# A change to a kernel

A Trainium2 kernel in raw Bass. Each change is traced through the code before it is run; then its result is given, and at the end why.

## The inputs

From the reference program:

~~~python
kernel_name = 'mk_cond_seq_d2_seqx_r4_b43e31'
~~~

The reference program's inputs, by name, type and shape:

~~~text
x: float32 [32, 256, 256]
cond_1024: float32 [32, 256]
L0_cond_w_norm1: float32 [256]
L0_cond_t1_w1: float32 [256, 256]
L0_cond_t1_b1: float32 [256]
L0_cond_t1_w2: float32 [256, 512]
L0_cond_t1_b2: float32 [512]
L0_cond_w_norm2: float32 [256]
L0_cond_t2_w1: float32 [256, 256]
L0_cond_t2_b1: float32 [256]
L0_cond_t2_w2: float32 [256, 512]
L0_cond_t2_b2: float32 [512]
L0_cond_wq: float32 [256, 256]
L0_cond_bq: float32 [256]
L0_cond_wk: float32 [256, 256]
L0_cond_bk: float32 [256]
L0_cond_wv: float32 [256, 256]
L0_cond_bv: float32 [256]
L0_cond_wo: float32 [256, 256]
L0_cond_bo: float32 [256]
L0_cond_w_gate: float32 [256, 1024]
L0_cond_w_up: float32 [256, 1024]
L0_cond_w_down: float32 [1024, 256]
L1_cond_ln_g: float32 [256]
L1_cond_ln_b: float32 [256]
L1_cond_Wg: float32 [256, 256]
L1_cond_bg: float32 [256]
L1_cond_Wb: float32 [256, 256]
L1_cond_bb: float32 [256]
L1_cond_Wqkv: float32 [768, 256]
L1_cond_bqkv: float32 [768]
L1_cond_Wp: float32 [256, 256]
L1_cond_bp: float32 [256]
L1_cond_W1: float32 [1024, 256]
L1_cond_b1: float32 [1024]
L1_cond_W2: float32 [256, 1024]
L1_cond_b2: float32 [256]
~~~

## The kernel

This version passes the check below. Parts that the changes do not touch are left out, as marked.

~~~python
from contextlib import ExitStack
import numpy as np
import concourse.bass as bass
from concourse import mybir
ALU = mybir.AluOpType
ACT = mybir.ActivationFunctionType
AX_X = mybir.AxisListType.X
F32 = mybir.dt.float32
F32R = mybir.dt.float32r
P = 128
B = 32
S = 256
D = 256
H = 16
HD = D // H
FF = 1024
KT = D // P
TT = S // P
FT = FF // P
PAIRS = FT // 2
# ... lines 21 to 23 left out
WCOLS = KT * 1024
EPS = 1e-5
RING = 3
FIRST_LOOPED, LAST_LOOPED = 3, 30
# ... lines 28 to 50 left out
class Events:
    def __init__(self, sem, layer):
# ... lines 53 to 55 left out
        self.gs_loaded = sem(f"gs_loaded{layer}")
        self.stack0 = sem(f"stack0{layer}")
        self.stack1 = sem(f"stack1{layer}")
        self.rows0 = sem(f"rows0{layer}")
        self.rows1 = sem(f"rows1{layer}")
        self.swapped = sem(f"swapped{layer}")
        self.s_made = sem(f"s_made{layer}")
        self.maxed = sem(f"maxed{layer}")
        self.t_made = sem(f"t_made{layer}")
        self.exped = sem(f"exped{layer}")
        self.pv_made = sem(f"pv_made{layer}")
        self.o_taken = sem(f"o_taken{layer}")
        self.o_turned = sem(f"o_turned{layer}")
        self.o_normed = sem(f"o_normed{layer}")
        self.a_turned = sem(f"a_turned{layer}")
        self.a_high = sem(f"a_high{layer}")
        self.a_low = sem(f"a_low{layer}")
        self.out_made = sem(f"out_made{layer}")
        self.res_added = sem(f"res_added{layer}")
        self.msA = sem(f"msA{layer}")
        self.rstdA = sem(f"rstdA{layer}")
        self.scaledA = sem(f"scaledA{layer}")
        self.turnedA = sem(f"turnedA{layer}")
        self.affineA = sem(f"affineA{layer}")
        self.highA = sem(f"highA{layer}")
        self.lowA = sem(f"lowA{layer}")
        self.msB = sem(f"msB{layer}")
        self.rstdB = sem(f"rstdB{layer}")
        self.scaledB = sem(f"scaledB{layer}")
        self.turnedB = sem(f"turnedB{layer}")
        self.affineB = sem(f"affineB{layer}")
        self.highB = sem(f"highB{layer}")
        self.lowB = sem(f"lowB{layer}")
        self.qk_made = sem(f"qk_made{layer}")
        self.qk_biased = sem(f"qk_biased{layer}")
        self.coss = sem(f"coss{layer}")
        self.sins = sem(f"sins{layer}")
        self.roped = sem(f"roped{layer}")
        self.qk_high = sem(f"qk_high{layer}")
        self.qk_low = sem(f"qk_low{layer}")
        self.v_made = sem(f"v_made{layer}")
        self.v_taken = sem(f"v_taken{layer}")
        self.m_turned = sem(f"m_turned{layer}")
        self.m_taken = sem(f"m_taken{layer}")
        self.gate_made = sem(f"gate_made{layer}")
        self.up_made = sem(f"up_made{layer}")
        self.gelued = sem(f"gelued{layer}")
        self.multed = sem(f"multed{layer}")
# ... lines 104 to 110 stand in the diff
        self.finished = sem(f"finished{layer}")
        self.link = sem(f"link{layer}")
def build_program(nc, x, w_all, w_small, vecs, condT, rows, tables, out):
    mid = nc.dram_tensor("mid", (B, S, D), F32, kind="Internal").ap()
    gs_rows = nc.dram_tensor("gs_rows", (B, 2 * D), F32, kind="Internal").ap()
    with ExitStack() as ctx:
        def sb(name, shape, dt=F32):
            return ctx.enter_context(nc.sbuf_tensor(name, shape, dt))
        def sem(name):
            return ctx.enter_context(nc.semaphore(name))
        wh = [sb(f"wh{c}", [P, WCOLS], F32R) for c in range(4)]
        wl = [sb(f"wl{c}", [P, WCOLS], F32R) for c in range(4)]
# ... lines 123 to 129 left out
        hid_h = sb("hid_h", [P, FT, S], F32R)
        hid_l = sb("hid_l", [P, FT, S], F32R)
        probs = sb("probs", [P, 2, TT, 4, S])
        val = sb("val", [P, RING, TT, H, HD + 1])
        rope = sb("rope", [P, 2, S])
        x_in = sb("x_in", [P, TT, D])
        x_res = sb("x_res", [P, TT, D])
        x_mid = sb("x_mid", [P, TT, D])
        x_ffn = sb("x_ffn", [P, TT, D])
        xn = sb("xn", [P, TT, D])
        nf = sb("nf", [P, KT, S])
        nah, nal = sb("nah", [P, KT, S], F32R), sb("nal", [P, KT, S], F32R)
        nbh, nbl = sb("nbh", [P, KT, S], F32R), sb("nbl", [P, KT, S], F32R)
        qk = sb("qk", [P, KT, 2, S])
        qk_sw = sb("qk_sw", [P, 2, S])
        qk_hl = sb("qk_hl", [P, KT, 4, S], F32R)
        gated = sb("gated", [P, 2, 2, S])
        oT = sb("oT", [P, 4, S])
# ... lines 148 to 154 left out
        attn = xn
        xnA = [x_in, qk_sw]
# ... lines 157 to 164 left out
        mxT = sb("mxT", [8, 2, S], F32R)
        st6 = [sb("st6a", [P, TT, 6]), sb("st6b", [P, TT, 6])]
        mv = [sb("mva", [P, TT, 2]), sb("mvb", [P, TT, 2])]
        ms = [sb("msa", [P, TT]), sb("msb", [P, TT])]
        rstd = [sb("rstda", [P, TT]), sb("rstdb", [P, TT])]
        mhalf = sb("mhalf", [P, TT])
        zero = sb("zero", [P, TT])
# ... lines 172 to 177 stand in the diff
        vectors_in = sem("vectors_in")
        staged = [sem(f"chunk{c}_in") for c in range(4)]
# ... lines 180 to 195 left out
        ev = [Events(sem, 0), Events(sem, 1)]
        def at(b):
            return slice(b, b + 1) if isinstance(b, int) else bass.ds(b, 1)
        def act_of(b):
            return not isinstance(b, int) or 0 <= b < B
        def wait(eng, s, b, per, c):
            if isinstance(b, int):
                if b >= B:
                    b, c = B - 1, per
                if b * per + c > 0:
                    eng.wait_ge(s, b * per + c)
            elif per == 1:
                eng.wait_ge(s, b + c)
            else:
# ... lines 210 to 227 stand in the diff
            uses = USES[L]
            u = [x[0] for x in uses].index(name)
            return d_bank[(m * len(uses) + u) % 3]
        def wait_dense(eng, L, i, name):
            uses = USES[L]
            n = len(uses)
            u = [x[0] for x in uses].index(name)
            for back in range(1, 2 * n):
                k = u - 3 * back
                it, slot = k // n, k % n
# ... lines 238 to 244 stand in the diff
                wait(eng, s, b, per, c)
                return
# ... lines 247 to 253 stand in the diff
                    step(r + j, (FIRST_LOOPED + j) % RING)
            for i in range(LAST_LOOPED, last_iteration(L) + 1):
                step(i, i % RING)
        block = ctx.enter_context(nc.Block())
# ... lines 258 to 269 stand in the diff
            pe.wait_ge(consts, 3)
            pe.wait_ge(vectors_in, 16 * 5)
            for net in range(2):
                for m in range(KT):
                    for k in range(KT):
                        last = mm(bank[0][:, (net * 2 + m) * B:(net * 2 + m + 1) * B],
# ... lines 276 to 306 left out
            for L in range(2):
                n = ev[L]
                ah, al = wh[0], wl[0]
# ... lines 310 to 348 left out
                def o_turn(i, m, b, tt):
                    o = dense(L, i, m, f"o{tt}")
                    wait(pe, n.o_taken, b, 4, 4)
                    wait_dense(pe, L, i, f"o{tt}")
                    for g in range(4):
                        last = turn(o[:, g * P:(g + 1) * P], oT[:, g, tt * P:(tt + 1) * P])
                    last.then_inc(n.o_turned, 1)
                def x_turn(i, m, b, name, src, ready, per, made):
# ... lines 357 to 363 left out
                def project_qk(i, m, b, t):
# ... lines 365 to 374 left out
                def project_v(i, m, b):
# ... lines 376 to 382 left out
                def project_out(i, m, b):
# ... lines 384 to 387 left out
                    for tt in range(TT):
# ... lines 389 to 391 left out
                        last = mm(o[:, tt * D:(tt + 1) * D], ones_r[:, :], obias[:, L, :], start=False, stop=True,
                                  skip_group_check=True)
                    last.then_inc(n.out_made, 1)
                def max_turn(i, m, b, half):
# ... lines 396 to 402 left out
                def ffn_in(i, m, b, name, w_h, w_l, p, made):
                    o = dense(L, i, m, name)
                    if name == "G0":
                        wait(pe, n.highB, b, 1, 1)
                        wait(pe, n.lowB, b, 1, 1)
                    wait_dense(pe, L, i, name)
                    for f in range(2):
                        c = (2 * p + f) * P
# ... lines 411 to 427 stand in the diff
                        if act_of(i):
                            scores(i, r_s, h)
                        if act_of(i - 1):
# ... lines 431 to 469 stand in the diff
            V = nc.vector
# ... lines 471 to 534 left out
            for L in range(2):
# ... lines 536 to 550 left out
                def stats(b, which, src, made):
# ... lines 552 to 570 left out
                def scale_x(b, which, src, dst, ready, done):
# ... lines 572 to 579 left out
                def halves(b, hi, lo, ready, high, low, used):
                    wait(dve, ready, b, 2, 2)
                    used()
                    V.tensor_copy(hi[:, :, :], nf[:, :, :]).then_inc(high, 1)
                    wait(dve, high, b, 1, 1)
                    V.tensor_tensor(lo[:, :, :], nf[:, :, :], hi[:, :, :].bitcast(F32), ALU.subtract).then_inc(low, 1)
                def norm_o(i, m, b, tt):
# ... lines 587 to 598 left out
                def attn_low(i, m, b):
                    o = dense(L, i, m, "oT")
                    wait(dve, n.a_high, b, 1, 1)
                    wait(dve, n.out_made, b - 1, 1, 1)
                    V.tensor_tensor(atl[:, :, :], o[:, :].rearrange("p (t n) -> p t n", t=KT), ath[:, :, :].bitcast(F32),
                                    ALU.subtract).then_inc(n.a_low, 1)
                def add_res(i, m, b):
# ... lines 606 to 608 left out
                    if L == 0:
                        wait(dve, n.ffn_copied, b - 1, 1, 1)
                    else:
                        wait(dve, n.shifted, b - 1, 1, 1)
                    V.tensor_tensor(x_mid[:, :, :], o[:, :].rearrange("p (t n) -> p t n", t=TT), x_res[:, :, :],
                                    ALU.add).then_inc(n.res_added, 1)
                    wait(dve, n.res_added, b, 1, 1)
                def times_cos(b, t):
                    wait(dve, n.qk_biased, b, 4, 2 * t + 2)
                    wait(dve, n.swapped, b, 128, 64 * t + 64)
                    V.tensor_tensor(qk[:, t, :, :], qk[:, t, :, :], rope[:, 0:1, :].broadcast_to([P, 2, S]),
# ... lines 620 to 637 stand in the diff
                    wait(dve, n.up_made, b, 4, p + 1)
                    V.tensor_tensor(gated[:, p % 2, :, :], gated[:, p % 2, :, :], o[:, :].rearrange("p (t n) -> p t n", t=2),
                                    ALU.mult).then_inc(n.multed, 1)
                def hid_lower(b, p):
                    wait(dve, n.h_high, b, 4, p + 1)
                    V.tensor_tensor(hid_l[:, 2 * p:2 * p + 2, :], gated[:, p % 2, :, :], hid_h[:, 2 * p:2 * p + 2, :].bitcast(F32),
                                    ALU.subtract).then_inc(n.h_low, 1)
                def scale_row(b):
                    wait(dve, n.scaledB, b, 2, 2)
                    wait(dve, n.gs_loaded, b, 16, 16)
# ... lines 648 to 706 stand in the diff
            A = nc.scalar.activation
# ... lines 708 to 719 left out
            for L in range(2):
# ... lines 721 to 733 left out
                def affine(i, m, b, name, which, made, done, free):
                    o = dense(L, i, m, name)
                    wait(act, made, b, 1, 1)
                    free()
                    for t in range(KT):
                        A(nf[:, t, :], o[:, t * S:(t + 1) * S], ACT.Identity, scale=mod[:, which, t, at(b)],
                          bias=mod[:, which + 1, t, at(b)]).then_inc(done, 1)
                def attn_high(i, m, b):
                    o = dense(L, i, m, "oT")
                    wait(act, n.a_turned, b, 1, 1)
                    wait(act, n.out_made, b - 1, 1, 1)
                    A(ath[:, :, :], o[:, :].rearrange("p (t n) -> p t n", t=KT), ACT.Copy).then_inc(n.a_high, 1)
# ... lines 746 to 756 stand in the diff
                          bias=vec[:, c:c + 1]).then_inc(n.qk_biased, 1)
                def qk_higher(b, t):
                    if L == 0:
                        wait(act, n.roped, b, 2, t + 1)
                    else:
                        wait(act, n.qk_biased, b, 4, 2 * t + 2)
                    wait(act, n.stack0 if t == 0 else n.stack1, b - 1, 96, 96)
                    A(qk_hl[:, t, 1:3, :], qk[:, t, :, :], ACT.Copy).then_inc(n.qk_high, 1)
                def take_m(i, m, b, half):
                    o = dense(L, i, m, "m" + "AB"[half])
                    wait(act, n.m_turned, b, 2, half + 1)
                    wait(act, n.rows0 if half == 0 else n.rows1, b - 1, 32, 32)
                    A(mxT[:, half, :], o[0:8, 0:S], ACT.Copy).then_inc(n.m_taken, 1)
                def take_v(i, m, b, r):
                    o = dense(L, i, m, "V")
                    wait(act, n.v_made, b, 1, 1)
                    wait(act, n.pv_made, b - RING, 4, 4)
                    A(val[:, r, :, :, 0:HD], o[:, :].rearrange("p (t h c) -> p t h c", t=TT, h=H),
                      ACT.Copy).then_inc(n.v_taken, 1)
                def gelu(i, m, b, p):
# ... lines 777 to 832 stand in the diff
            G = nc.gpsimd
            G.memset(ident[:, :], 0.0).then_inc(consts, 1)
            pool.wait_ge(consts, 2)
            G.affine_select(out=ident[:, :], in_=ident[:, :], compare_op=ALU.not_equal, fill=1.0, base=0,
                            pattern=[[-1, P]], channel_multiplier=1).then_inc(consts, 1)
            pool.wait_ge(presets, 2)
            for L in range(2):
                n = ev[L]
                def root(b, which, made, done, used, per):
                    wait(pool, made, b, 6, 6)
                    wait(pool, used, b - 1, per, per)
                    G.tensor_tensor(rstd[which][:, :], ms[which][:, :], mhalf[:, :], ALU.pow).then_inc(done, 1)
# ... lines 845 to 854 stand in the diff
                            wait(pool, n.gs_loaded, i - 2, 16, 16)
                            wait(pool, n.scaledB, i - 2, 2, 2)
                            wait(pool, n.stored, i - 3, 16, 16)
                            G.tensor_tensor(x_outs[1], x_mid[:, :, :], gs[:, 1:2, :].broadcast_to([P, TT, D]),
                                            ALU.add).then_inc(n.shifted, 1)
                            wait(pool, n.shifted, i - 2, 1, 1)
                            wait(pool, n.scaled_row, i - 2, 1, 1)
                            G.tensor_tensor(x_outs[1], x_outs[1], x_ffn[:, :, :], ALU.add).then_inc(n.finished, 1)
                    if L == 0:
# ... lines 864 to 869 stand in the diff
                            G.tensor_tensor(x_ffn[:, :, :], x_mid[:, :, :], zero[:, :].unsqueeze(2).broadcast_to([P, TT, D]),
                                            ALU.add).then_inc(n.ffn_copied, 1)
                run(pool, L, step)
        @block.sync
        def _(sp):
            for dst, src in ((vec[:, :], vecs), (cond[:, :, :], condT), (small[:, :, :], w_small), (bo_row, rows),
                             (rope[:, :, :], tables)):
                sp.dma_start(dst, src).then_inc(vectors_in, 16)
# ... lines 878 to 883 left out
            for L in range(2):
# ... lines 885 to 889 left out
                def load_x(b):
                    wait(sp, n.turnedA if L == 0 else n.scaledA, b - 1, 1 if L == 0 else 2, 1 if L == 0 else 2)
                    sp.dma_start(x_in[:, :, :], tokens(src, b)).then_inc(n.x_loaded, 16)
                def load_res(b):
                    wait(sp, n.res_added, b - 1, 1, 1)
                    sp.dma_start(x_res[:, :, :], tokens(src, b)).then_inc(n.res_loaded, 16)
                def load_gs(b):
                    wait(sp, n.finished, b - 1, 1, 1)
                    sp.dma_start(gs.rearrange("p a n -> p (a n)"),
                                 gs_rows[at(b), :].partition_broadcast(P)).then_inc(n.gs_loaded, 16)
# ... lines 900 to 906 stand in the diff
                    wait(sp, n.t_made, b - RING, H, H)
                    for par in range(2):
                        for piece, js in enumerate((slice(1, 3), slice(1, 4, 2), slice(0, 3, 2))):
                            p0 = 64 * par + HD * piece
                            sp.dma_start(stack[p0:p0 + HD, r, HALF * t:HALF * (t + 1), :, :].bitcast(F32),
                                         qk_hl[64 * par:64 * par + 64, t, js, :].bitcast(F32))\
                              .then_inc(n.stack0 if t == 0 else n.stack1, 16)
                def max_rows(b, r, half):
                    wait(sp, n.m_taken, b, 2, half + 1)
                    for par in range(2):
                        p0 = 64 * par + ROWS
                        sp.dma_start(stack[p0:p0 + 1, r, HALF * half:HALF * (half + 1), 0, :].bitcast(F32),
# ... lines 919 to 959 stand in the diff
                    for r in range(RING):
                        for par in range(2):
# ... lines 962 to 972 stand in the diff
def kernel(**inputs):
# ... lines 974 to 983 left out
    q1, k1, v1 = (qkv[:, :, j].reshape(D, D).T for j in range(3))
# ... lines 985 to 1021 left out
~~~

## The check

Each version is built for the chip and then run in the instruction-level simulator with its race detector on. The run must end, and the outputs must be finite and agree with the reference within bounds. A version can fail by a data race, a semaphore race, a deadlock, NaN or inf, wrong values, a read of memory that it has not written, or a refusal by the build. The simulator fills memory that was never written with NaN and refuses most reads of bytes that still belong to an earlier tile. The race detector takes semaphore waits and drains, with what follows from them, as order. Queue order serves between TensorE's matmuls and transposes, except in the row-tile case below; on another engine it does not order a compute instruction's write after an earlier compute instruction's read, whatever the distance. It also counts as data races, when nothing orders them, two engines on one PSUM bank and 32-partition quadrant, reads included; two matmuls from different row tiles of one tiling mode into one bank and quadrant; and two Pool instructions in which different Q7 cores both read or both write the same 16 partitions, the cores being counted from each operand's start partition. A wait on an engine's compute instruction covers its earlier compute instructions. Most reads of SBUF or PSUM bytes last written under another tensor's name are refused, padding included.

## Change 1, to the kernel above

~~~diff
--- before.py
+++ after.py
@@ -104,7 +104,8 @@
         self.h_high = sem(f"h_high{layer}")
         self.h_low = sem(f"h_low{layer}")
         self.down_made = sem(f"down_made{layer}")
-        self.ffn_added = sem(f"ffn_added{layer}")
+        self.ffn_added0 = sem(f"ffn_added0{layer}")
+        self.ffn_added1 = sem(f"ffn_added1{layer}")
         self.ffn_copied = sem(f"ffn_copied{layer}")
         self.shifted = sem(f"shifted{layer}")
         self.scaled_row = sem(f"scaled_row{layer}")
@@ -172,6 +173,7 @@
         turn_mark = sb("turn_mark", [P, 1])
         rc = sb("rc", [P, TT, H])
         x_outs = [x_ffn, gated[:, 1]]
+        swaps = [qk_sw[:, :, :], gated[:, 1]]
         gs = gated[:, 0]
         bank = [ctx.enter_context(nc.psum_tensor(f"bank{k}", [P, 512], F32)) for k in range(8)]
         s_bank, t_bank, o_bank, d_bank = bank[0:2], bank[2:4], bank[4], bank[5:8]
@@ -210,18 +212,19 @@
                 eng.wait_ge(s, b * per + c)
         def ring_uses(L):
             n = ev[L]
-            uses = [("o0", -2, n.o_normed, 2, 1), ("o1", -2, n.o_normed, 2, 2), ("TA", 1, n.affineA, 2, 2),
-                    ("oT", -2, n.a_low, 1, 1), ("q0", 1, n.qk_biased, 4, 2), ("out", -2, n.res_added, 1, 1),
-                    ("q1", 1, n.qk_biased, 4, 4)]
             if L == 0:
-                uses += [("TB", -2, n.affineB, 2, 2), ("dn", -3, n.ffn_added, 1, 1)]
-            uses += [("mA", 0, n.m_taken, 2, 1), ("V", 1, n.v_taken, 1, 1)]
-            if L == 0:
-                uses += [("G0", -2, n.gelued, 4, 1), ("U0", -2, n.multed, 4, 1)]
-            uses += [("mB", 0, n.m_taken, 2, 2)]
-            if L == 0:
-                for p in range(1, PAIRS):
-                    uses += [(f"G{p}", -2, n.gelued, 4, p + 1), (f"U{p}", -2, n.multed, 4, p + 1)]
+                uses = [("out", -2, n.res_added, 1, 1), ("d0", -3, n.ffn_added0, 1, 1), ("q0", 1, n.qk_biased, 4, 2),
+                        ("q1", 1, n.qk_biased, 4, 4), ("TB", -2, n.affineB, 2, 2), ("d1", -3, n.ffn_added1, 1, 1),
+                        ("mA", 0, n.m_taken, 2, 1), ("V", 1, n.v_taken, 1, 1), ("TA", 2, n.affineA, 2, 2),
+                        ("G0", -2, n.gelued, 4, 1), ("U0", -2, n.multed, 4, 1), ("mB", 0, n.m_taken, 2, 2),
+                        ("G1", -2, n.gelued, 4, 2), ("U1", -2, n.multed, 4, 2), ("o0", -1, n.o_normed, 2, 1),
+                        ("o1", -1, n.o_normed, 2, 2), ("G2", -2, n.gelued, 4, 3), ("U2", -2, n.multed, 4, 3),
+                        ("oT", -1, n.a_low, 1, 1), ("G3", -2, n.gelued, 4, 4), ("U3", -2, n.multed, 4, 4)]
+            else:
+                uses = [("q0", 1, n.qk_biased, 4, 2), ("o0", -2, n.o_normed, 2, 1), ("o1", -2, n.o_normed, 2, 2),
+                        ("q1", 1, n.qk_biased, 4, 4), ("oT", -2, n.a_low, 1, 1), ("V", 1, n.v_taken, 1, 1),
+                        ("out", -2, n.res_added, 1, 1), ("mA", 0, n.m_taken, 2, 1), ("TA", 2, n.affineA, 2, 2),
+                        ("mB", 0, n.m_taken, 2, 2)]
             return uses
         USES = [ring_uses(0), ring_uses(1)]
         def dense(L, i, m, name):
@@ -238,7 +241,7 @@
                 _, off, s, per, c = uses[slot]
                 b = i + it + off
                 if isinstance(i, int):
-                    if i + it < -1:
+                    if i + it < -2:
                         return
                     if not act_of(b):
                         continue
@@ -247,7 +250,7 @@
         def last_iteration(L):
             return 34 if L == 0 else 33
         def run(eng, L, step):
-            for i in range(-1, FIRST_LOOPED):
+            for i in range(-2, FIRST_LOOPED):
                 step(i, i % RING)
             with eng.Fori(FIRST_LOOPED, LAST_LOOPED - RING + 1, RING) as r:
                 for j in range(RING):
@@ -258,12 +261,12 @@
         @block.tensor
         def _(pe):
             mm = nc.tensor.matmul
-            def exact(o, pairs, start=True):
+            def exact(o, pairs, start=True, stop=True):
                 n = len(pairs)
                 for k, ((ah, al), (bh, bl)) in enumerate(pairs):
                     mm(o, ah, bh, start=start and k == 0, stop=False, skip_group_check=True)
                     mm(o, al, bh, start=False, stop=False, skip_group_check=True)
-                    last = mm(o, ah, bl, start=False, stop=k == n - 1, skip_group_check=True)
+                    last = mm(o, ah, bl, start=False, stop=stop and k == n - 1, skip_group_check=True)
                 return last
             def turn(o, a):
                 return mm(o, a, ident[:, :], start=True, stop=True, is_transpose=True)
@@ -411,17 +414,55 @@
                         last = exact(o[:, f * S:(f + 1) * S], [((w(w_h, k, c, c + P), w(w_l, k, c, c + P)),
                                                                (nbh[:, k, :], nbl[:, k, :])) for k in range(KT)])
                     last.then_inc(made, 1)
-                def ffn_out(i, m, b):
-                    o = dense(L, i, m, "dn")
-                    wait(pe, n.h_low, b, 4, 4)
-                    wait(pe, n.h_high, b, 4, 4)
-                    wait_dense(pe, L, i, "dn")
-                    for tt in range(TT):
-                        c = slice(tt * P, (tt + 1) * P)
-                        last = exact(o[:, tt * D:(tt + 1) * D], [((hid_h[:, k, c], hid_l[:, k, c]),
-                                                                 (wh[3][:, k * D:(k + 1) * D], wl[3][:, k * D:(k + 1) * D]))
-                                                                for k in range(FT)])
-                    last.then_inc(n.down_made, 1)
+                def ffn_out(i, m, b, tt, part):
+                    o = dense(L, i, m, f"d{tt}")
+                    if tt == 0 and part == 0:
+                        wait(pe, n.h_low, b, 4, 4)
+                        wait(pe, n.h_high, b, 4, 4)
+                    if part == 0:
+                        wait_dense(pe, L, i, f"d{tt}")
+                    c = slice(tt * P, (tt + 1) * P)
+                    for k in range(part * FT // 2, (part + 1) * FT // 2):
+                        last = exact(o[:, 0:D], [((hid_h[:, k, c], hid_l[:, k, c]),
+                                                  (wh[3][:, k * D:(k + 1) * D], wl[3][:, k * D:(k + 1) * D]))],
+                                     start=k == 0, stop=k == FT - 1)
+                    if part == 1:
+                        last.then_inc(n.down_made, 1)
+                def ffn_pair(i, m, p):
+                    if act_of(i - 2):
+                        ffn_in(i, m, i - 2, f"G{p}", wh[1], wl[1], p, n.gate_made)
+                        ffn_in(i, m, i - 2, f"U{p}", wh[2], wl[2], p, n.up_made)
+                def dense_work(i, m, h):
+                    if L == 0:
+                        if h == 0 and act_of(i - 2):
+                            project_out(i, m, i - 2)
+                        if h in (1, 3, 6, 8) and act_of(i - 3):
+                            ffn_out(i, m, i - 3, h // 6, h in (3, 8))
+                        if h in (2, 4) and act_of(i + 1):
+                            project_qk(i, m, i + 1, h // 4)
+                        if h == 5 and act_of(i - 2):
+                            x_turn(i, m, i - 2, "TB", xn, n.scaledB, TT, n.turnedB)
+                        if h == 9 and act_of(i):
+                            max_turn(i, m, i, 0)
+                        if h == 10 and act_of(i + 1):
+                            project_v(i, m, i + 1)
+                        if h == 13 and act_of(i + 2):
+                            x_turn(i, m, i + 2, "TA", xnA[L], n.scaledA, TT, n.turnedA)
+                    else:
+                        if h in (0, 3) and act_of(i + 1):
+                            project_qk(i, m, i + 1, h // 3)
+                        if h in (1, 2) and act_of(i - 2):
+                            o_turn(i, m, i - 2, h - 1)
+                        if h == 4 and act_of(i - 2):
+                            x_turn(i, m, i - 2, "oT", attn, n.o_normed, TT, n.a_turned)
+                        if h == 6 and act_of(i + 1):
+                            project_v(i, m, i + 1)
+                        if h == 7 and act_of(i - 2):
+                            project_out(i, m, i - 2)
+                        if h == 9 and act_of(i):
+                            max_turn(i, m, i, 0)
+                        if h == 11 and act_of(i + 2):
+                            x_turn(i, m, i + 2, "TA", xnA[L], n.scaledA, TT, n.turnedA)
                 def step(i, m):
                     r_s, r_t = m, (m - 1) % RING
                     for h in range(H):
@@ -431,39 +472,22 @@
                             scores_t(i - 1, r_t, h)
                             if h in (5, 9, 13):
                                 pv(i - 1, r_t, h // 4 - 1)
-                        if h == 0 and act_of(i - 2):
-                            o_turn(i, m, i - 2, 0)
-                        if h == 1 and act_of(i - 2):
-                            o_turn(i, m, i - 2, 1)
-                        if h == 2 and act_of(i + 1):
-                            x_turn(i, m, i + 1, "TA", xnA[L], n.scaledA, TT, n.turnedA)
-                        if h == 3 and act_of(i - 2):
-                            x_turn(i, m, i - 2, "oT", attn, n.o_normed, TT, n.a_turned)
-                        if h == 4 and act_of(i + 1):
-                            project_qk(i, m, i + 1, 0)
-                        if h == 5 and act_of(i - 2):
-                            project_out(i, m, i - 2)
-                        if h == 6 and act_of(i + 1):
-                            project_qk(i, m, i + 1, 1)
-                        if L == 0 and h == 8 and act_of(i - 2):
-                            x_turn(i, m, i - 2, "TB", xn, n.scaledB, TT, n.turnedB)
-                        if L == 0 and h == 8 and act_of(i - 3):
-                            ffn_out(i, m, i - 3)
-                        if h == 9 and act_of(i):
-                            max_turn(i, m, i, 0)
-                        if h == 12 and act_of(i + 1):
-                            project_v(i, m, i + 1)
-                    if L == 0 and act_of(i - 2):
-                        ffn_in(i, m, i - 2, "G0", wh[1], wl[1], 0, n.gate_made)
-                        ffn_in(i, m, i - 2, "U0", wh[2], wl[2], 0, n.up_made)
+                        dense_work(i, m, h)
+                    if L == 0:
+                        ffn_pair(i, m, 0)
                     if act_of(i):
                         max_turn(i, m, i, 1)
                     if act_of(i - 1):
                         pv(i - 1, r_t, 3)
-                    if L == 0 and act_of(i - 2):
-                        for p in range(1, PAIRS):
-                            ffn_in(i, m, i - 2, f"G{p}", wh[1], wl[1], p, n.gate_made)
-                            ffn_in(i, m, i - 2, f"U{p}", wh[2], wl[2], p, n.up_made)
+                    if L == 0:
+                        ffn_pair(i, m, 1)
+                        if act_of(i - 1):
+                            o_turn(i, m, i - 1, 0)
+                            o_turn(i, m, i - 1, 1)
+                        ffn_pair(i, m, 2)
+                        if act_of(i - 1):
+                            x_turn(i, m, i - 1, "oT", attn, n.o_normed, TT, n.a_turned)
+                        ffn_pair(i, m, 3)
                 run(pe, L, step)
         @block.vector
         def _(dve):
@@ -620,18 +644,17 @@
                                     ALU.mult).then_inc(n.coss, 1)
                 def times_sin(b, t):
                     wait(dve, n.swapped, b, 128, 64 * t + 64)
-                    V.tensor_tensor(qk_sw[:, :, :], qk_sw[:, :, :], rope[:, 1:2, :].broadcast_to([P, 2, S]),
-                                    ALU.mult).then_inc(n.sins, 1)
+                    V.tensor_tensor(swaps[t], swaps[t], rope[:, 1:2, :].broadcast_to([P, 2, S]), ALU.mult).then_inc(n.sins, 1)
                 def qk_lower(b, t):
                     wait(dve, n.qk_high, b, 2, t + 1)
                     V.tensor_tensor(qk_hl[:, t, 0:4:3, :], qk[:, t, :, :], qk_hl[:, t, 1:3, :].bitcast(F32),
                                     ALU.subtract).then_inc(n.qk_low, 1)
-                def add_ffn(i, m, b):
-                    o = dense(L, i, m, "dn")
-                    wait(dve, n.down_made, b, 1, 1)
-                    wait(dve, n.ffn_copied, b, 1, 1)
-                    V.tensor_tensor(x_ffn[:, :, :], o[:, :].rearrange("p (t n) -> p t n", t=TT), x_ffn[:, :, :],
-                                    ALU.add).then_inc(n.ffn_added, 1)
+                def add_ffn(i, m, b, tt):
+                    o = dense(L, i, m, f"d{tt}")
+                    wait(dve, n.down_made, b, 2, tt + 1)
+                    if tt == 0:
+                        wait(dve, n.ffn_copied, b, 1, 1)
+                    V.tensor_tensor(x_ffn[:, tt, :], o[:, 0:D], x_ffn[:, tt, :], ALU.add).then_inc(n.ffn_added1 if tt else n.ffn_added0, 1)
                 def gate_up(i, m, b, p):
                     o = dense(L, i, m, f"U{p}")
                     wait(dve, n.gelued, b, 4, p + 1)
@@ -648,59 +671,77 @@
                     V.tensor_tensor(xn2[:, :, :], xn2[:, :, :], gs[:, 0:1, :].broadcast_to([P, TT, D]),
                                     ALU.mult).then_inc(n.scaled_row, 1)
                 xn2 = x_ffn
+                def input_halves(i):
+                    def used(b=i + 1):
+                        wait(dve, n.v_made, b, 1, 1)
+                    halves(i + 2, nah, nal, n.affineA, n.highA, n.lowA, used)
+                def ffn_mult(i, m, p):
+                    if act_of(i - 2):
+                        gate_up(i, m, i - 2, p)
+                        hid_lower(i - 2, p)
+                def more_of_layer1(i, m, h):
+                    if h == 1 and act_of(i - 2):
+                        add_res(i, m, i - 2)
+                        stats(i - 2, 1, x_mid, n.msB)
+                    if h == 3 and act_of(i - 2):
+                        wait(dve, n.a_turned, i - 2, 1, 1)
+                        scale_x(i - 2, 1, x_mid, xn, n.rstdB, n.scaledB)
+                    if h in (5, 9) and act_of(i - 3):
+                        add_ffn(i, m, i - 3, h // 6)
+                    if h in (6, 8) and act_of(i + 1):
+                        times_cos(i + 1, h // 8)
+                        times_sin(i + 1, h // 8)
+                    if h == 7 and act_of(i - 2):
+                        def usedb(b=i - 3):
+                            wait(dve, n.up_made, b, 4, 4)
+                        halves(i - 2, nbh, nbl, n.affineB, n.highB, n.lowB, usedb)
+                    if h in (10, 12) and act_of(i + 1):
+                        qk_lower(i + 1, h // 12)
+                    if h == 10 and act_of(i + 2):
+                        stats(i + 2, 0, x_in, n.msA)
+                    if h == 12 and act_of(i + 2):
+                        scale_x(i + 2, 0, x_in, xnA[L], n.rstdA, n.scaledA)
+                def more_of_layer2(i, m, h):
+                    if h in (1, 2) and act_of(i - 2):
+                        norm_o(i, m, i - 2, h - 1)
+                    if h in (3, 6) and act_of(i + 1):
+                        qk_lower(i + 1, h // 6)
+                    if h == 5 and act_of(i - 2):
+                        attn_low(i, m, i - 2)
+                    if h == 6 and act_of(i + 2):
+                        stats(i + 2, 0, x_in, n.msA)
+                    if h == 8 and act_of(i - 2):
+                        add_res(i, m, i - 2)
+                        stats(i - 2, 1, x_mid, n.msB)
+                    if h == 9 and act_of(i + 2):
+                        wait(dve, n.turnedA, i + 1, 1, 1)
+                        scale_x(i + 2, 0, x_in, xnA[L], n.rstdA, n.scaledA)
+                    if h == 11 and act_of(i - 2):
+                        wait(dve, n.finished, i - 3, 1, 1)
+                        scale_x(i - 2, 1, x_mid, xn2, n.rstdB, n.scaledB)
+                        scale_row(i - 2)
+                    if h == 12 and act_of(i + 2):
+                        input_halves(i)
                 def step(i, m):
                     for h in range(H):
                         if act_of(i):
                             maxima(i, h)
-                        if h == 0 and act_of(i + 1):
-                            stats(i + 1, 0, x_in, n.msA)
-                        if h == 1:
-                            if act_of(i - 2):
-                                norm_o(i, m, i - 2, 0)
-                            if act_of(i + 1):
-                                if L == 1:
-                                    wait(dve, n.turnedA, i, 1, 1)
-                                scale_x(i + 1, 0, x_in, xnA[L], n.rstdA, n.scaledA)
-                        if h == 2 and act_of(i - 2):
-                            norm_o(i, m, i - 2, 1)
-                        if h == 3 and act_of(i + 1):
-                            def used(b=i):
-                                wait(dve, n.v_made, b, 1, 1)
-                            halves(i + 1, nah, nal, n.affineA, n.highA, n.lowA, used)
-                        if h == 4 and act_of(i - 2):
-                            attn_low(i, m, i - 2)
-                        if h == 6:
-                            if act_of(i - 2):
-                                add_res(i, m, i - 2)
-                                stats(i - 2, 1, x_mid, n.msB)
-                        if h == 7 and act_of(i - 2):
-                            if L == 0:
-                                wait(dve, n.a_turned, i - 2, 1, 1)
-                                scale_x(i - 2, 1, x_mid, xn, n.rstdB, n.scaledB)
-                            else:
-                                wait(dve, n.finished, i - 3, 1, 1)
-                                scale_x(i - 2, 1, x_mid, xn2, n.rstdB, n.scaledB)
-                                scale_row(i - 2)
-                        if L == 0 and h == 9 and act_of(i - 3):
-                            add_ffn(i, m, i - 3)
-                        if L == 0 and h == 8 and act_of(i + 1):
-                            times_cos(i + 1, 0)
-                            times_sin(i + 1, 0)
-                        if L == 0 and h == 10 and act_of(i - 2):
-                            def usedb(b=i - 3):
-                                wait(dve, n.up_made, b, 4, 4)
-                            halves(i - 2, nbh, nbl, n.affineB, n.highB, n.lowB, usedb)
-                        if L == 0 and h == 12 and act_of(i + 1):
-                            times_cos(i + 1, 1)
-                            times_sin(i + 1, 1)
-                        if h == (12 if L == 0 else 8) and act_of(i + 1):
-                            qk_lower(i + 1, 0)
-                        if h == (15 if L == 0 else 10) and act_of(i + 1):
-                            qk_lower(i + 1, 1)
-                    if L == 0 and act_of(i - 2):
-                        for p in range(PAIRS):
-                            gate_up(i, m, i - 2, p)
-                            hid_lower(i - 2, p)
+                        if L == 0:
+                            more_of_layer1(i, m, h)
+                        else:
+                            more_of_layer2(i, m, h)
+                    if L == 0:
+                        if act_of(i + 2):
+                            input_halves(i)
+                        ffn_mult(i, m, 0)
+                        ffn_mult(i, m, 1)
+                        if act_of(i - 1):
+                            norm_o(i, m, i - 1, 0)
+                            norm_o(i, m, i - 1, 1)
+                        ffn_mult(i, m, 2)
+                        if act_of(i - 1):
+                            attn_low(i, m, i - 1)
+                        ffn_mult(i, m, 3)
                 run(dve, L, step)
         @block.scalar
         def _(act):
@@ -746,11 +787,9 @@
                 def qk_bias(i, m, b, t):
                     o = dense(L, i, m, f"q{t}")
                     wait(act, n.qk_made, b, 2, t + 1)
-                    if L == 0 and t == 0:
-                        wait(act, n.roped, b - 1, 2, 2)
                     wait(act, n.qk_low, b - 1, 2, t + 1)
                     if L == 0 and t == 1:
-                        wait(act, n.roped, b, 2, 1)
+                        wait(act, n.h_low, b - 4, 4, 4)
                     for q in range(2):
                         c = V_BQK[L] + 2 * t + q
                         A(qk[:, t, q, :], o[:, q * S:(q + 1) * S], ACT.Identity,
@@ -777,56 +816,79 @@
                     o = dense(L, i, m, f"G{p}")
                     wait(act, n.gate_made, b, 4, p + 1)
                     wait(act, n.h_low, b, 4, p - 1)
+                    if p == 1:
+                        wait(act, n.roped, b + 3, 2, 2)
                     A(gated[:, p % 2, :, :], o[:, :].rearrange("p (t n) -> p t n", t=2), ACT.Gelu).then_inc(n.gelued, 1)
                 def hid_higher(b, p):
                     wait(act, n.multed, b, 4, p + 1)
-                    wait(act, n.down_made, b - 1, 1, 1)
+                    wait(act, n.down_made, b - 1, 2, 2)
                     A(hid_h[:, 2 * p:2 * p + 2, :], gated[:, p % 2, :, :], ACT.Copy).then_inc(n.h_high, 1)
+                def input_affine(i, m):
+                    def free_a(b=i + 1):
+                        wait(act, n.lowA, b, 1, 1)
+                        if L == 0:
+                            wait(act, n.lowB, b - 3, 1, 1)
+                    affine(i, m, i + 2, "TA", 0 if L == 0 else 4, n.turnedA, n.affineA, free_a)
+                def more_of_layer1(i, m, h):
+                    if h in (3, 5) and act_of(i + 1):
+                        qk_bias(i, m, i + 1, h // 5)
+                    if h == 6 and act_of(i - 2):
+                        def free_b(b=i + 1):
+                            wait(act, n.lowA, b, 1, 1)
+                        affine(i, m, i - 2, "TB", 2, n.turnedB, n.affineB, free_b)
+                    if h in (9, 11) and act_of(i + 1):
+                        qk_higher(i + 1, h // 11)
+                    if h == 10 and act_of(i):
+                        take_m(i, m, i, 0)
+                    if h == 11 and act_of(i + 1):
+                        take_v(i, m, i + 1, (m + 1) % RING)
+                    if h == 14 and act_of(i + 2):
+                        input_affine(i, m)
+                def more_of_layer2(i, m, h):
+                    if h in (1, 4) and act_of(i + 1):
+                        qk_bias(i, m, i + 1, h // 4)
+                    if h in (2, 5) and act_of(i + 1):
+                        qk_higher(i + 1, h // 5)
+                    if h == 4 and act_of(i - 2):
+                        attn_high(i, m, i - 2)
+                    if h == 7 and act_of(i + 1):
+                        take_v(i, m, i + 1, (m + 1) % RING)
+                    if h == 10 and act_of(i):
+                        take_m(i, m, i, 0)
+                    if h == 11 and act_of(i + 2):
+                        input_affine(i, m)
+                def ffn_gelu(i, m, p):
+                    if act_of(i - 2):
+                        gelu(i, m, i - 2, p)
+                def ffn_high(i, p):
+                    if act_of(i - 2):
+                        hid_higher(i - 2, p)
                 def step(i, m):
                     for h in range(H):
                         if act_of(i - 1):
                             exps(i - 1, h)
                             if h in (6, 10, 14):
                                 take_o(i - 1, h // 4 - 1)
-                        if h == 2 and act_of(i + 1):
-                            def free_a(b=i):
-                                wait(act, n.lowA, b, 1, 1)
-                                if L == 0:
-                                    wait(act, n.lowB, b - 3, 1, 1)
-                            affine(i, m, i + 1, "TA", 0 if L == 0 else 4, n.turnedA, n.affineA, free_a)
-                        if h == 3 and act_of(i - 2):
-                            attn_high(i, m, i - 2)
-                        if h == 5 and act_of(i + 1):
-                            qk_bias(i, m, i + 1, 0)
-                        if h == (9 if L == 0 else 7) and act_of(i + 1):
-                            qk_bias(i, m, i + 1, 1)
-                        if L == 1 and h == 7 and act_of(i + 1):
-                            qk_higher(i + 1, 0)
-                        if L == 1 and h == 9 and act_of(i + 1):
-                            qk_higher(i + 1, 1)
-                        if L == 0 and h == 9 and act_of(i - 2):
-                            def free_b(b=i + 1):
-                                wait(act, n.lowA, b, 1, 1)
-                            affine(i, m, i - 2, "TB", 2, n.turnedB, n.affineB, free_b)
-                        if h == 10 and act_of(i):
-                            take_m(i, m, i, 0)
-                        if L == 0 and h == 12 and act_of(i + 1):
-                            qk_higher(i + 1, 0)
-                        if h == 13 and act_of(i + 1):
-                            take_v(i, m, i + 1, (m + 1) % RING)
-                        if L == 0 and h == 14 and act_of(i + 1):
-                            qk_higher(i + 1, 1)
-                    if L == 0 and act_of(i - 2):
-                        gelu(i, m, i - 2, 0)
+                        if L == 0:
+                            more_of_layer1(i, m, h)
+                        else:
+                            more_of_layer2(i, m, h)
+                    if L == 0:
+                        ffn_gelu(i, m, 0)
                     if act_of(i):
                         take_m(i, m, i, 1)
                     if act_of(i - 1):
                         take_o(i - 1, 3)
-                    if L == 0 and act_of(i - 2):
-                        for p in range(PAIRS):
-                            hid_higher(i - 2, p)
-                            if p + 1 < PAIRS:
-                                gelu(i, m, i - 2, p + 1)
+                    if L == 0:
+                        ffn_high(i, 0)
+                        ffn_gelu(i, m, 1)
+                        ffn_high(i, 1)
+                        ffn_gelu(i, m, 2)
+                        if act_of(i - 1):
+                            attn_high(i, m, i - 1)
+                        ffn_high(i, 2)
+                        ffn_gelu(i, m, 3)
+                        ffn_high(i, 3)
                 run(act, L, step)
         @block.gpsimd
         def _(pool):
@@ -845,10 +907,10 @@
                 def rope_sum(b, t):
                     wait(pool, n.coss, b, 2, t + 1)
                     wait(pool, n.sins, b, 2, t + 1)
-                    G.tensor_tensor(qk[:, t, :, :], qk[:, t, :, :], qk_sw[:, :, :], ALU.add).then_inc(n.roped, 1)
+                    G.tensor_tensor(qk[:, t, :, :], qk[:, t, :, :], swaps[t], ALU.add).then_inc(n.roped, 1)
                 def step(i, m):
-                    if act_of(i + 1):
-                        root(i + 1, 0, n.msA, n.rstdA, n.scaledA, 2)
+                    if L == 1 and act_of(i + 2):
+                        root(i + 2, 0, n.msA, n.rstdA, n.scaledA, 2)
                     if act_of(i - 2):
                         root(i - 2, 1, n.msB, n.rstdB, n.scaledB, 2)
                         if L == 1:
@@ -864,6 +926,8 @@
                         if act_of(i + 1):
                             rope_sum(i + 1, 0)
                             rope_sum(i + 1, 1)
+                        if act_of(i + 2):
+                            root(i + 2, 0, n.msA, n.rstdA, n.scaledA, 2)
                         if act_of(i - 2):
                             wait(pool, n.stored, i - 3, 16, 16)
                             wait(pool, n.res_added, i - 2, 1, 1)
@@ -900,7 +964,7 @@
                 def swap(b, t):
                     wait(sp, n.qk_biased, b, 4, 2 * t + 2)
                     for q in range(4):
-                        sp.dma_start(qk_sw[32 * q:32 * q + 32, :, :],
+                        sp.dma_start(swaps[t][32 * q:32 * q + 32, :, :],
                                      qk[32 * (q ^ 1):32 * (q ^ 1) + 32, t, :, :]).then_inc(n.swapped, 16)
                 def build_stack(b, r, t):
                     wait(sp, n.qk_low, b, 2, t + 1)
@@ -919,41 +983,42 @@
                                      mxT[HALF * par:HALF * (par + 1), half, :].bitcast(F32))\
                           .then_inc(n.rows0 if half == 0 else n.rows1, 16)
                 def store(b):
-                    wait(sp, n.ffn_added if L == 0 else n.finished, b, 1, 1)
+                    wait(sp, n.ffn_added1 if L == 0 else n.finished, b, 1, 1)
                     sp.dma_start(tokens(dst, b), x_outs[L][:, :, :]).then_inc(n.stored, 16)
                 def step(i, m):
-                    if act_of(i + 2):
-                        load_x(i + 2)
                     if L == 0:
-                        if act_of(i + 1):
-                            swap(i + 1, 0)
+                        if act_of(i + 2):
+                            load_x(i + 2)
                         if act_of(i - 1):
                             load_res(i - 1)
                         if act_of(i + 1):
+                            swap(i + 1, 0)
                             swap(i + 1, 1)
                         if act_of(i - 3):
                             store(i - 3)
+                        if act_of(i + 1):
+                            build_stack(i + 1, (m + 1) % RING, 0)
                         if act_of(i):
                             max_rows(i, m, 0)
                         if act_of(i + 1):
-                            build_stack(i + 1, (m + 1) % RING, 0)
                             build_stack(i + 1, (m + 1) % RING, 1)
                     else:
-                        if act_of(i - 1):
-                            load_res(i - 1)
+                        if act_of(i + 2):
+                            load_x(i + 2)
+                        if act_of(i - 2):
+                            load_gs(i - 2)
                         if act_of(i + 1):
                             build_stack(i + 1, (m + 1) % RING, 0)
                             build_stack(i + 1, (m + 1) % RING, 1)
+                        if act_of(i - 1):
+                            load_res(i - 1)
+                        if act_of(i):
+                            max_rows(i, m, 0)
                         if act_of(i - 2):
                             store(i - 2)
-                        if act_of(i - 1):
-                            load_gs(i - 1)
-                        if act_of(i):
-                            max_rows(i, m, 0)
                     if act_of(i):
                         max_rows(i, m, 1)
                 if L == 0:
-                    load_x(0)
                     sp.wait_ge(split, 8)
                     sp.wait_ge(row_made, 1)
                     sp.wait_ge(consts, 3)
@@ -962,11 +1027,10 @@
                             p0 = 64 * par + ROWS
                             sp.dma_start(stack[p0:p0 + 1, r, :, 1, :].bitcast(F32), ones[0:SLOTS, :]).then_inc(ones_in, 16)
                 else:
-                    sp.wait_ge(ev[0].down_made, B)
+                    sp.wait_ge(ev[0].down_made, 2 * B)
                     sp.dma_start(stage2[:, :], w_all[4]).then_inc(staged2, 16)
                     sp.wait_ge(ev[0].stored, 16 * B)
                     sp.dma_start(bo_row, rows).then_inc(staged2, 16)
-                    load_x(0)
                 run(sp, L, step)
             sp.wait_ge(ev[1].stored, 16 * B)
     return nc
~~~

### Trace

1. Hunks in order.
 - Events: `ffn_added` becomes `ffn_added0` and `ffn_added1`.
 - Buffers: `swaps = [qk_sw[:, :, :], gated[:, 1]]`.
 - `ring_uses`: new orders over the three `d_bank` banks, 21 uses in layer 0 and 10 in layer 1; `TA` at i+2, and `o0`, `o1`, `oT` at i-1 in layer 0.
 - `wait_dense` and `run`: the first iteration is now -2.
 - TensorE: `exact` gains `stop`; `ffn_out` is split by token half (`d0`, `d1`) and by contraction half, so `down_made` counts 2 per batch; dense work is reordered.
 - VectorE: `times_sin` on `swaps[t]`; `add_ffn` per half; the schedule is reordered.
 - ScalarE: `qk_bias` loses both `roped` waits and gains `h_low`; `gelu` p=1 waits for `roped`; reordered.
 - Pool: `rope_sum` reads `swaps[t]`; `root` A moves to i+2.
 - SP: `swap` writes `swaps[t]`; both swaps are adjacent; `load_x(0)` moves into the step; the layer switch waits for `2 * B`.

2. Bank ring. Layer 0 has 21 uses, so the bank is u % 3; layer 1 has 10, so it is (m+u) % 3, which agrees with the global index. TensorE order in layer 0 is out(0), d0 at h1 and h3, q0 at h2, q1 at h4, TB at h5, d1 at h6 and h8, mA, V, TA, G0, U0, mB, G1, U1, o0, o1, G2, U2, oT, G3, U3: the list order. d0 holds bank 1 while q0 uses bank 2, and d1 holds bank 2 while nothing else dense runs at h7.

3. Does a wait in the Fori name an inactive batch? Looped i runs 3 to 29. d0 precedes TB (slot 4) and d1 precedes TA (slot 8), both with it=0, so b=i-3=0 at i=3. Slots 0 to 2 look back to oT, G3 and U3 with it=-1, giving b=1, 0, 0 at i=3. At i=29, TA names 31. All are active. At i=-2, the `i + it < -2` return has no earlier user to miss.

4. Split accumulation. For k=0, `start=k == 0` starts the group; later k pass False, and part 1 continues in the same bank with no other start there. `d1` runs likewise. `hid_h` is rewritten only after `wait(act, n.down_made, b - 1, 2, 2)`, which covers both halves. The layer switch waits for 64 = `2 * B`. The counts agree.

5. Normalised input one iteration earlier. `nf` for A at i+2 waits for `lowA` of i+1 and `lowB` of i-2; that `lowB` comes at VectorE h7 of the same iteration, before ScalarE's h14. `affine` B then waits for `lowA` of i+1, from the end of iteration i-1. `nah` is overwritten after `v_made` of i+1 at TensorE h10, which covers both QK projections. These orders close.

6. `attn = xn`. Can `norm_o(i-1)` overwrite the `xn` that TB of i-2 still reads? VectorE has by then run `halves(i - 2, nbh, nbl, n.affineB, ...)`, and `affineB` follows `turnedB`. That read is finished.

7. FFN tail for deadlock. TensorE: pair 1, o0, o1, pair 2, oT, pair 3. o1 needs `gelued` 2; U2 needs `o_normed` 1; oT needs `o_normed` 2. VectorE does both norms right after pair 1, before mult 2. ScalarE does gelu 2, then `attn_high`, then high 2, and `a_turned` needs none of the later ones. At h5, TB needs `ffn_added0`, which VectorE does at its h5 from `down_made` at h3. No cycle appears.

8. `gated[:, 1]` as a swap buffer. For b=i+1, `qk_bias` t=1 waits `n.h_low, b - 4, 4, 4`, that is batch i-3, whose p=3 is the last reader of the half (`h_low` follows `h_high`). The swap DMA waits for that bias. In the other direction, gelu p=1 of i-2 waits for `roped` of b+3=i+1, count 2. Gelu p=3 comes later on the same engine. Contents and lifetime close in both directions.

9. `qk_sw`. The swap of b, t=0 waits for `qk_biased`, which waits for `qk_low` of b-1, count 1, itself behind `qk_high` and `roped` of b-1, count 1. So the removal of the t=0 `roped` wait leaves no hazard on this buffer.

10. The other removed wait: `wait(act, n.roped, b, 2, 1)` in t=1. What else did it order? `swap(b, t)` issues four DMAs, each with `.then_inc(n.swapped, 16)`, for both t on one semaphore. Batch 0: swap 0 adds 64 and swap 1 adds 64. `times_cos(0, 0)` and `times_sin(0, 0)` wait for `swapped` >= 64; t=1 waits for 128. With the old line, swap 1 needed `qk_biased` 4, then `roped` 1, then `coss` and `sins` 1, then `swapped` 64: all of swap 0 had landed before swap 1 was issued.

11. Does anything now replace that chain? Swap 1 waits for `qk_biased` of b, count 4. ScalarE's t=1 bias waits for `qk_made` 2, `qk_low` of b-1 and `h_low` of b-4. `qk_made` 2 comes from `project_qk` at TensorE h4, whose q1 bank waits for slot 0, `res_added` of i-2. None of these mentions batch b's swap 0. On SP, `swap(i + 1, 0)` and `swap(i + 1, 1)` are adjacent with no wait for `swapped` between them. TensorE's h4 and ScalarE's h5 do not wait for VectorE's h6 `times_cos`.

12. So at i=-1, b=0, up to eight DMAs can be in flight on `swapped`. The value 64 can be made of three DMAs of swap 0 and one of swap 1, or of partial engine counts. Can queue order save it? All come from SP, but the Trainium skill's DMA page says completion is not FIFO per issuing engine and warns that two in-flight DMAs sharing one semaphore can pass a wait before the first has landed. The wait for 64 is thus one that different increments can meet, and the read of `qk_sw` behind it is unordered with swap 0's write. The same holds for every later batch at 128b+64.

13. Comparison: `build_stack` for t=0 and t=1 uses `stack0` and `stack1`, and the row DMAs use `rows0` and `rows1`; each wait there takes a full group's total. Only `swapped` shares two groups with a wait between them.

14. Remaining places. In layer 1, `load_gs(i - 2)` follows `finished` of i-3, and `store(i - 2)` precedes only `max_rows` half 1; `x_in` and `mid` reads follow `stored` at 16*B. Layer 0's `add_ffn` tt=1 inherits the `ffn_copied` wait from tt=0 on the same engine. Some bodies, such as `norm_o` and `project_qk`, are left out; the finding does not need them.

15. Weighing. Banks, counts and buffer lifetimes close. The one fault is `swapped`: the partial wait at 64 can be met by swap 1's increments, from the first batch on. It is a property of the wait graph, independent of timing, and is met as a semaphore race before any value is compared; the stale read of `qk_sw` is its data side. The forecast is a failure by semaphore race.

Verdict before the run: it fails with a semaphore race (chance of passing: 8 in 100).

### Result

The version failed with a semaphore race.

~~~text
SemaphoreRace: DVE (I-5739) waits for semaphore $134 swapped0 >= 64, which can be met by SP (I-10528) (incremented it to 16), SP (I-10529) (incremented it to 32), SP (I-10530) (incremented it to 48), SP (I-10531) (incremented it to 64) and also by SP (I-10533) (incremented it to 80), SP (I-10534) (incremented it to 96), SP (I-10535) (incremented it to 112), SP (I-10536) (incremented it to 128): on hardware the wait may pass after either.
~~~

## Trying a fix

Steps 10 to 12 of the trace found this fault. Here DVE I-5739 waits for `swapped0` >= 64; SP I-10528 to I-10531 are batch 0's swap 0, I-10533 to I-10536 its swap 1. Swap 1 must be issued only after swap 0's 64 have landed.

~~~diff
--- before.py
+++ after.py
@@ -964,4 +964,6 @@
                 def swap(b, t):
                     wait(sp, n.qk_biased, b, 4, 2 * t + 2)
+                    if t == 1:
+                        wait(sp, n.swapped, b, 128, 64)
                     for q in range(4):
                         sp.dma_start(swaps[t][32 * q:32 * q + 32, :, :],
~~~

Swap 1's increments now follow all those that the wait for 128b+64 counts. The next batch's swap 0 stands on SP behind `build_stack` for t=1, whose `qk_low` 2 follows `roped` 2 and the wait for the full 128. SP waits only for its own issued DMAs, so no cycle arises, and no semaphore is added. `swaps` and the removed `roped` waits stay as changed. The risk is a second fault in the large reordering or in left-out bodies. Chance of passing: 77 in 100.

The patched version passed the check.

The pass confirms that the added SP wait removes the reported race and that no second fault shows in this check; the patched version was not run on a chip. It cures the fault with more order than needed: the transfers of the two swaps no longer overlap. "Swap 1 must be issued only after swap 0's 64 have landed" holds only while both share `swapped`. One semaphore per `t`, declared in `Events`, raised in `swap` and awaited in `times_cos` and `times_sin` with a count of 64 per batch, would be another cure.

## Why change 1 failed

The rule that decides the case is that, where the increments of a semaphore are DMAs', an increment which a wait for at least a count did not count is safe only when it is ordered after that wait or after the increments that it counted. The Trainium skill's DMA page agrees: completion is not FIFO per issuing engine.

Before the change `wait(act, n.roped, b, 2, 1)` protected `times_cos` and `times_sin`. A chip would be harmed (not run): `times_cos` could overwrite `qk` while swap 0 still reads it.

The trace in hindsight. Steps 10 to 12 decided it, and they hold. Step 12 names the `qk_sw` read; the overwrite of swap 0's source by `times_cos` is a second consequence of the same wait. Step 13's "Only `swapped` shares two groups" rests partly on left-out lines, because the waits on `staged2` are not printed. Step 14 admits unseen bodies. The doubts closed in steps 2 to 9 concern code that the patched version keeps, apart from the SP wait added in `swap`, so its pass bears them out in the simulator. The trace named no second fault.

To carry over. When a change drops a wait that kept two DMA groups apart, even where each group now has its own buffer, check whether they still share a semaphore with a wait at a partial total; the dropped wait may have been what ordered the increments.
